# A change to a kernel

A Trainium2 kernel in Tile. Each change is traced through the code before it is run; then its result is given, and at the end why.

## The inputs

The reference program's inputs, by name, type and shape:

~~~text
x: float32 [64, 128, 256]
ctx_1024: float32 [64, 128, 256]
L0_xattn_Wq: float32 [256, 16]
L0_xattn_bq: float32 [16]
L0_xattn_Wout: float32 [256, 256]
L0_xattn_bout: float32 [256]
L0_ffn_w_gate: float32 [704, 256]
L0_ffn_w_up: float32 [704, 256]
L0_ffn_w_down: float32 [256, 704]
~~~

## The kernel

This version passes the check below.

~~~python
from contextlib import ExitStack
import numpy as np
import concourse.bass as bass
import concourse.bacc as bacc
import concourse.tile as tile
from concourse import mybir
from concourse.bass_utils import run_bass_kernel_spmd
from concourse.masks import make_identity
from concourse._compat import with_exitstack
F32 = mybir.dt.float32
F16 = mybir.dt.float16
BF16 = mybir.dt.bfloat16
I32 = mybir.dt.int32
I16 = mybir.dt.int16
U16 = mybir.dt.uint16
AF = mybir.ActivationFunctionType
ALU = mybir.AluOpType
AX = mybir.AxisListType
PSUM = bass.MemoryType.PSUM
P = 128
D = 256
NF = 704
NB = NF // 16
XB = D // 16
EPS = 1e-5
TINY = 1e-12
XS = 1024.0
MAGIC_PAT = 1.5 * 2.0**29
MAGIC_HALF = 1.5 * 2.0**22
NEG = -3.0e38
@with_exitstack
def xattn_ffn(ctx: ExitStack, tc: tile.TileContext, x, cx, wqx, wqc, bq, wo, bo, wgu, wd, out):
    nc = tc.nc
    PE, V, A, G, SP = nc.tensor, nc.vector, nc.scalar, nc.gpsimd, nc.sync
    const = ctx.enter_context(tc.tile_pool(name="const", bufs=1))
    res = ctx.enter_context(tc.tile_pool(name="res", bufs=1))
    X = [res.tile([P, 4, D], F32, name=f"X{q}") for q in range(16)]
    WgH = res.tile([P, 2, 11, P], F16, name="WgH")
    WgL = res.tile([P, 2, 11, P], F16, name="WgL")
    WdH = res.tile([P, 2, 11, P], F16, name="WdH")
    WdL = res.tile([P, 2, 6, P], F16, name="WdL")
    O = [res.tile([P, D], F32, name=f"O{g}") for g in range(4)]
    mO = res.tile([P, 4], F32, name="mO")
    mv = [res.tile([P, 4, 2], F32, name=f"mv{q}") for q in range(16)]
    ident = const.tile([P, P], F32, name="ident")
    make_identity(nc, ident)
    ones = const.tile([P, P], F32, name="ones")
    V.memset(ones, 1.0)
    c_half = const.tile([P, 1], F32, name="c_half")
    V.memset(c_half, 0.5)
    c_eps = const.tile([P, 1], F32, name="c_eps")
    V.memset(c_eps, EPS)
    pidx = const.tile([P, 1], I32, name="pidx")
    G.iota(pidx, pattern=[[0, 1]], base=0, channel_multiplier=1)
    bits_i = const.tile([P, 7], I32, name="bits_i")
    bits = const.tile([P, 7], U16, name="bits")
    for k in range(7):
        V.tensor_single_scalar(bits_i[:, k : k + 1], pidx, 64 >> k, ALU.bitwise_and)
    V.tensor_copy(bits, bits_i)
    gscale = const.tile([P, 1], F32, name="gscale")
    dscale = const.tile([P, 1], F32, name="dscale")
    hscale = const.tile([P, 1], F32, name="hscale")
    ug = const.tile([P, 1], F32, name="ug")
    ud = const.tile([P, 1], F32, name="ud")
    def skew(W):
        for k in range(7):
            s = 64 >> k
            n = P + s - 1
            V.copy_predicated(W[:, 0:n], bits[:, k : k + 1].broadcast_to([P, n]), W[:, s : s + n])
    def snap(y, k16, c, a):
        V.tensor_scalar(c, k16, 0.25, -0.125, ALU.mult, ALU.add)
        V.tensor_scalar(a.bitcast(I16), c.bitcast(I16), MAGIC_PAT, MAGIC_PAT, ALU.add, ALU.subtract)
        V.tensor_scalar(y, a, MAGIC_HALF, MAGIC_HALF, ALU.add, ALU.subtract)
    with ExitStack() as ph1:
        wp = ph1.enter_context(tc.tile_pool(name="wp", bufs=1))
        wt2 = ph1.enter_context(tc.tile_pool(name="wt2", bufs=2))
        cxp = ph1.enter_context(tc.tile_pool(name="cxp", bufs=2))
        xp = ph1.enter_context(tc.tile_pool(name="xp", bufs=2))
        ps_t = ph1.enter_context(tc.tile_pool(name="ps_t", bufs=2, space=PSUM))
        ps_q = ph1.enter_context(tc.tile_pool(name="ps_q", bufs=2, space=PSUM))
        ps_m = ph1.enter_context(tc.tile_pool(name="ps_m", bufs=2, space=PSUM))
        Wg = wp.tile([P, 11, D], F32, name="Wg")
        Wdn = wp.tile([P, 2, NF], F32, name="Wdn")
        Wqx = wp.tile([P, 2, 32], F32, name="Wqx")
        Wqc = wp.tile([P, 2, 32], F32, name="Wqc")
        Bq = wp.tile([P, 1], F32, name="Bq")
        Wo = wp.tile([P, 2, D], F32, name="Wo")
        Bo = wp.tile([P, D], F32, name="Bo")
        SP.dma_start(Wg, wgu)
        SP.dma_start(Wdn, wd)
        SP.dma_start(Wqx, wqx)
        SP.dma_start(Wqc, wqc)
        SP.dma_start(Bq, bq)
        for q in range(16):
            SP.dma_start(X[q], x[:, q])
        ctiles = []
        for j in range(4):
            for kt in range(2):
                t = cxp.tile([P, 4, 512], F32, tag="ct", name=f"ct{j}_{kt}")
                SP.dma_start(t, cx[kt, :, j])
                ctiles.append(t)
        SP.dma_start(Wo, wo)
        SP.dma_start(Bo, bo.partition_broadcast(P))
        sg = wp.tile([P, 11, XB], F32, name="sg")
        rg = wp.tile([P, 11, XB], F32, name="rg")
        V.tensor_reduce(sg, Wg.rearrange("p r (j b) -> p r b j", b=XB), AX.X, ALU.max, apply_absolute_value=True)
        V.tensor_scalar(sg, sg, 1.0 / 6.0, TINY, ALU.mult, ALU.max)
        V.reciprocal(rg, sg)
        sd = wp.tile([P, 2, NB], F32, name="sd")
        rd = wp.tile([P, 2, NB], F32, name="rd")
        V.tensor_reduce(sd, Wdn.rearrange("p r (j b) -> p r b j", b=NB), AX.X, ALU.max, apply_absolute_value=True)
        V.tensor_scalar(sd, sd, 1.0 / 6.0, TINY, ALU.mult, ALU.max)
        V.reciprocal(rd, sd)
        st3 = wp.tile([P, 3], F32, name="st3")
        V.tensor_reduce(st3[:, 0:1], sg.rearrange("p r b -> p (r b)"), AX.X, ALU.max)
        V.tensor_reduce(st3[:, 1:2], sd.rearrange("p r b -> p (r b)"), AX.X, ALU.max)
        sq = wp.tile([P, 11, XB], F32, name="sq")
        V.tensor_tensor(sq, sg, sg, ALU.mult)
        rown = wp.tile([P, 11], F32, name="rown")
        V.tensor_reduce(rown, sq, AX.X, ALU.add)
        V.tensor_reduce(st3[:, 2:3], rown, AX.X, ALU.max)
        dg = wp.tile([P, 3, P], F32, name="dg")
        for k in range(3):
            V.tensor_scalar(dg[:, k], ident, st3[:, k : k + 1], None, ALU.mult)
        pm = ps_m.tile([P, 512], F32, tag="m", name="pm_w")
        PE.matmul(pm[:, 0 : 3 * P], ones, dg.rearrange("p k n -> p (k n)"), start=True, stop=True)
        gm = wp.tile([P, 3], F32, name="gm")
        V.tensor_reduce(gm, pm[:, 0 : 3 * P].rearrange("p (k n) -> p k n", n=P), AX.X, ALU.max)
        V.tensor_scalar(gm[:, 2:3], gm[:, 2:3], 1024.0 * 576.0, None, ALU.mult)
        p2 = wp.tile([P, 3], F32, name="p2")
        V.tensor_single_scalar(p2.bitcast(I32), gm.bitcast(I32), 0x7F800000, ALU.bitwise_and)
        ip2 = wp.tile([P, 3], F32, name="ip2")
        V.reciprocal(ip2, p2)
        V.tensor_scalar(gscale, ip2[:, 0:1], 4096.0, None, ALU.mult)
        V.tensor_scalar(dscale, ip2[:, 1:2], 4096.0, None, ALU.mult)
        V.tensor_scalar(hscale, ip2[:, 2:3], 16384.0, None, ALU.mult)
        V.tensor_scalar(ug, p2[:, 0:1], 1.0 / (4096.0 * XS), None, ALU.mult)
        V.tensor_scalar(ud, p2[:, 1:2], p2[:, 2:3], 1.0 / (4096.0 * 16384.0), ALU.mult, ALU.mult)
        V.tensor_scalar(sg, sg, gscale, None, ALU.mult)
        V.tensor_scalar(sd, sd, dscale, None, ALU.mult)
        HgN = wp.tile([P, 2, 11, P], F16, name="HgN")
        LgN = wp.tile([P, 2, 11, P], F16, name="LgN")
        HdN = wp.tile([P, 2, 2 * NF], F16, name="HdN")
        LdN = wp.tile([P, 2, 6 * P], F16, name="LdN")
        G.memset(LdN[:, :, NF : 6 * P], 0.0)
        def wchunk(w4, s3, r3, nb, hi, lo, name):
            R = w4.shape[1]
            n = R * w4.shape[2]
            sh = [P, R, 16, nb]
            z = w4.rearrange("p r n -> p (r n)")
            k16 = wt2.tile([P, 1408], I16, tag="k", name=f"wk{name}")[:, 0:n]
            c = wt2.tile([P, 1408], BF16, tag="c", name=f"wc{name}")[:, 0:n]
            y = c
            wv = z
            def v4(t):
                return t.rearrange("p (r j b) -> p r j b", r=R, b=nb)
            for r in range(R):
                G.tensor_tensor(
                    v4(z)[:, r],
                    w4[:, r].rearrange("p (j b) -> p j b", b=nb),
                    r3[:, r].unsqueeze(1).broadcast_to([P, 16, nb]),
                    ALU.mult,
                )
            A.activation(k16, z, AF.Identity, bias=c_half, scale=4.0)
            snap(y, k16, c, c)
            V.tensor_tensor(v4(wv), v4(y), s3.unsqueeze(2).broadcast_to(sh), ALU.mult)
            hi(wv)
            lo(wv)
        for i, (a0, a1) in enumerate(((0, 4), (4, 8), (8, 11))):
            R = a1 - a0
            def vhi(t):
                return t[:, :, a0:a1, :].rearrange("p h c n -> p c h n")
            def wv4(t):
                return t.rearrange("p (c h n) -> p c h n", c=R, n=P)
            wchunk(
                Wg[:, a0:a1],
                sg[:, a0:a1],
                rg[:, a0:a1],
                XB,
                lambda t: A.copy(vhi(HgN), wv4(t)),
                lambda t: V.tensor_tensor(vhi(LgN), wv4(t), vhi(HgN), ALU.subtract),
                f"g{i}",
            )
        def dv(t):
            return t.rearrange("p (r n) -> p r n", n=NF)
        def dhi(t):
            A.copy(HdN[:, :, 0:NF], dv(t))
            A.copy(HdN[:, :, NF : 2 * NF], dv(t))
        wchunk(
            Wdn,
            sd,
            rd,
            NB,
            dhi,
            lambda t: V.tensor_tensor(LdN[:, :, 0:NF], dv(t), HdN[:, :, 0:NF], ALU.subtract),
            "d",
        )
        SP.dma_start_transpose(WgH.rearrange("p h c n -> p (h c) n"), HgN.rearrange("p h c n -> p (h c n)"))
        SP.dma_start_transpose(WgL.rearrange("p h c n -> p (h c) n"), LgN.rearrange("p h c n -> p (h c n)"))
        SP.dma_start_transpose(WdH.rearrange("p h c n -> p (h c) n"), HdN.rearrange("p h n -> p (h n)"))
        SP.dma_start_transpose(WdL.rearrange("p h c n -> p (h c) n"), LdN.rearrange("p h n -> p (h n)"))
        qT = wp.tile([P, 16, 16, 8], F32, name="qT")
        kT = wp.tile([P, 16, P], F32, name="kT")
        Vn = wp.tile([P, 4, 16, 16], F32, name="Vn")
        for hq in range(4):
            xTs = []
            for g in range(4):
                q = hq * 4 + g
                bst = xp.tile([P, 4, 6], F32, tag="bst", name=f"bst{q}")
                for i in range(4):
                    V.bn_stats(bst[:, i], X[q][:, i])
                for i in range(4):
                    V.bn_aggr(mv[q][:, i], bst[:, i])
                sd1 = xp.tile([P, 4], F32, tag="sd1", name=f"sd1_{q}")
                A.activation(sd1, mv[q][:, :, 1], AF.Sqrt, bias=c_eps)
                rs1 = xp.tile([P, 4], F32, tag="rs1", name=f"rs1_{q}")
                V.reciprocal(rs1, sd1)
                pt = ps_t.tile([P, 2, 512], F32, tag="t", name=f"pt{q}")
                for i in range(4):
                    xn = xp.tile([P, D], F32, tag="xn", bufs=6, name=f"xn{q}_{i}")
                    G.tensor_scalar(xn, X[q][:, i], mv[q][:, i, 0:1], rs1[:, i : i + 1], ALU.subtract, ALU.mult)
                    for kt in range(2):
                        PE.transpose(pt[:, kt, i * P : (i + 1) * P], xn[:, kt * P : (kt + 1) * P], ident)
                xT = xp.tile([P, 2, 512], F32, tag="xT", bufs=4, name=f"xT{q}")
                A.copy(xT, pt)
                xTs.append(xT)
            pq = ps_q.tile([P, 512], F32, tag="q", name=f"pq{hq}")
            for kt in range(2):
                for g in range(4):
                    PE.matmul(
                        pq[32 * g : 32 * g + 32],
                        Wqx[:, kt],
                        xTs[g][:, kt],
                        start=(kt == 0),
                        stop=(kt == 1),
                        tile_position=(0, 32 * g),
                        skip_group_check=True,
                    )
            A.activation(qT[:, 4 * hq : 4 * hq + 4].rearrange("p h b r -> p (h b r)"), pq, AF.Identity, bias=Bq)
        pg = ps_m.tile([P, 512], F32, tag="m", name="pg")[:, 0:P]
        for j in range(4):
            pk = ps_q.tile([P, 512], F32, tag="q", name=f"pk{j}")
            for kt in range(2):
                for g in range(4):
                    PE.matmul(
                        pk[32 * g : 32 * g + 32],
                        Wqc[:, kt],
                        ctiles[2 * j + kt][:, g],
                        start=(kt == 0),
                        stop=(kt == 1),
                        tile_position=(0, 32 * g),
                        skip_group_check=True,
                    )
            A.activation(kT[:, 4 * j : 4 * j + 4].rearrange("p b t -> p (b t)"), pk, AF.Identity, bias=Bq)
            for i in range(4):
                b = 4 * j + i
                PE.matmul(pg, kT[:, b], qT[:, :, b, :], start=(b == 0), stop=(b == 15))
            pv = ps_m.tile([P, 4, P], F32, tag="m", name=f"pv{j}")
            for i in range(4):
                PE.transpose(pv[:, i], kT[:, 4 * j + i], ident)
            V.tensor_copy(
                Vn[:, :, 4 * j : 4 * j + 4, :].rearrange("p g b c -> p b g c"),
                pv.rearrange("p b (g c) -> p b g c", c=32)[:, :, :, 0:16],
            )
        W = wp.tile([P, 2 * P], F32, name="Wcor")
        V.tensor_copy(W.rearrange("p (a s) -> p a s", a=2), pg.unsqueeze(1).broadcast_to([P, 2, P]))
        skew(W)
        pc = ps_q.tile([P, 512], F32, tag="q", name="pc")[:, 0:P]
        PE.matmul(pc, ones, W[:, 0:P], start=True, stop=True)
        C = wp.tile([P, P], F32, name="C")
        C2 = wp.tile([P, P], F32, name="C2")
        C3 = wp.tile([P, P], F32, name="C3")
        V.tensor_copy(C, pc)
        ma = wp.tile([P, 8], F32, name="ma")
        mb = wp.tile([P, 8], F32, name="mb")
        V.max(ma, C)
        nbias = wp.tile([P, 1], F32, name="nbias")
        V.tensor_scalar(nbias, ma[:, 0:1], -1.0 / 1024.0, None, ALU.mult)
        E = wp.tile([P, P], F32, name="E")
        A.activation(E, C, AF.Exp, bias=nbias, scale=1.0 / 1024.0)
        V.match_replace(C2, ma, C, NEG)
        V.max(mb, C2)
        V.memset(mb[:, 4:8], NEG)
        V.match_replace(C3, mb, C2, NEG)
        V.tensor_tensor(C2, C, C3, ALU.not_equal)
        E2 = wp.tile([P, P], F32, name="E2")
        es = wp.tile([P, 1], F32, name="es")
        V.tensor_tensor(E2, E, C2, ALU.mult)
        V.tensor_reduce(es, E2, AX.X, ALU.add)
        V.reciprocal(es, es)
        M = wp.tile([P, 2 * P], F32, name="M")
        V.tensor_scalar(
            M.rearrange("p (a s) -> p a s", a=2), E2.unsqueeze(1).broadcast_to([P, 2, P]), es, None, ALU.mult
        )
        skew(M)
        R3 = xp.tile([P, 1024], F32, tag="xT", bufs=4, name="R3")
        pr = ps_t.tile([P, 2, 512], F32, tag="t", name="pr")
        Vf = Vn.rearrange("p g b c -> p (g b c)")
        for k in range(2):
            PE.matmul(pr[:, k], M[:, 0:P], Vf[:, k * 512 : (k + 1) * 512], start=True, stop=True)
        for k in range(2):
            A.copy(R3[:, k * 512 : (k + 1) * 512], pr[:, k])
        for g in range(4):
            po = ps_q.tile([P, 512], F32, tag="q", name=f"po{g}")[:, 0:D]
            R3v = R3[:, g * D : (g + 1) * D].rearrange("p (m e) -> p e m", e=2)
            for e in range(2):
                PE.matmul(po, R3v[:, e], Wo[:, e], start=(e == 0), stop=(e == 1))
            V.tensor_tensor(O[g], po, Bo, ALU.add)
            V.tensor_reduce(mO[:, g : g + 1], O[g], AX.X, ALU.add)
        V.tensor_scalar(mO, mO, 1.0 / D, None, ALU.mult)
    xs = ctx.enter_context(tc.tile_pool(name="xs", bufs=2))
    hs = ctx.enter_context(tc.tile_pool(name="hs", bufs=2))
    ps_g = ctx.enter_context(tc.tile_pool(name="ps_g", bufs=2, space=PSUM))
    ps_d = ctx.enter_context(tc.tile_pool(name="ps_d", bufs=2, space=PSUM))
    xTm = {}
    def x_steps(q, i0, nt):
        g = q % 4
        sh = [P, nt, XB]
        Xq = X[q][:, i0 : i0 + nt]
        nm = f"{q}_{i0}"
        n = nt * D
        def tl(shape, dt, tag, full, **kw):
            t = xs.tile(full, dt, tag=tag, name=f"{tag}_{nm}", **kw)
            return t
        neg = tl(None, F32, "neg", [P, 4])[:, 0:nt]
        ssq = tl(None, F32, "ssq", [P, 4])[:, 0:nt]
        cc = tl(None, F32, "cc", [P, 4, D])[:, 0:nt]
        junk = tl(None, BF16, "junk", [P, D])
        am = tl(None, F32, "am", [P, 4, XB])[:, 0:nt]
        y0 = tl(None, F32, "y0", [P, 4])[:, 0:nt]
        t0 = tl(None, F32, "t0", [P, 4])[:, 0:nt]
        rz = tl(None, F32, "rz", [P, 4, XB])[:, 0:nt]
        shb = tl(None, BF16, "shb", [P, 4, XB])[:, 0:nt]
        s16 = tl(None, F16, "s16", [P, 2, 4, XB])[:, :, 0:nt]
        z = tl(None, F32, "z", [P, 4, D])[:, 0:nt]
        k16 = tl(None, I16, "k16", [P, 4, D])[:, 0:nt]
        c = tl(None, BF16, "c", [P, 4, D])[:, 0:nt]
        a = tl(None, BF16, "a", [P, 4, D])[:, 0:nt]
        y = tl(None, BF16, "y", [P, 4, D])[:, 0:nt]
        hl = tl(None, F16, "xhl", [P, 4, 2, D])[:, 0:nt]
        xT = tl(None, F16, "xT", [P, 4, 4, P])[:, 0:nt]
        def s1():
            G.tensor_tensor(Xq, Xq, O[g].unsqueeze(1).broadcast_to([P, nt, D]), ALU.add)
            V.tensor_scalar(neg, mv[q][:, i0 : i0 + nt, 0], mO[:, g : g + 1], -1.0, ALU.add, ALU.mult)
            for i in range(nt):
                A.activation(cc[:, i], Xq[:, i], AF.Identity, bias=neg[:, i : i + 1])
                A.activation(junk, Xq[:, i], AF.Square, bias=neg[:, i : i + 1], accum_out=ssq[:, i : i + 1])
        def s2():
            V.tensor_reduce(am, cc.rearrange("p t (j b) -> p t b j", b=XB), AX.X, ALU.max, apply_absolute_value=True)
            V.tensor_scalar(ssq, ssq, 1.0 / D, EPS, ALU.mult, ALU.add)
            V.tensor_single_scalar(y0.bitcast(I32), ssq.bitcast(I32), 1, ALU.logical_shift_right)
            V.tensor_scalar(y0.bitcast(I32), y0.bitcast(I32), -1.0, float(0x5F3759DF), ALU.mult, ALU.add)
            for _ in range(3):
                G.tensor_tensor(t0, y0, y0, ALU.mult)
                G.tensor_tensor(t0, t0, ssq, ALU.mult)
                G.tensor_scalar(t0, t0, -0.5, 1.5, ALU.mult, ALU.add)
                G.tensor_tensor(y0, y0, t0, ALU.mult)
        def s3():
            yb = y0.unsqueeze(2).broadcast_to(sh)
            V.scalar_tensor_tensor(am, am, XS / 6.0, yb, ALU.mult, ALU.mult)
            V.tensor_scalar(am, am, XS * TINY, None, ALU.max)
            V.reciprocal(rz, am)
            V.scalar_tensor_tensor(rz, rz, XS, yb, ALU.mult, ALU.mult)
            A.copy(shb, am)
            A.copy(s16[:, 0], shb)
            V.tensor_tensor(s16[:, 1], am, s16[:, 0], ALU.subtract)
            for i in range(nt):
                G.tensor_tensor(
                    z[:, i].rearrange("p (j b) -> p j b", b=XB),
                    cc[:, i].rearrange("p (j b) -> p j b", b=XB),
                    rz[:, i].unsqueeze(1).broadcast_to([P, 16, XB]),
                    ALU.mult,
                )
        def s4():
            A.activation(k16, z, AF.Identity, bias=c_half, scale=4.0)
            snap(y, k16, c, a)
            for e in range(2):
                V.tensor_tensor(
                    hl[:, :, e].rearrange("p t (j b) -> p t j b", b=XB),
                    y.rearrange("p t (j b) -> p t j b", b=XB),
                    s16[:, e].unsqueeze(2).broadcast_to([P, nt, 16, XB]),
                    ALU.mult,
                )
            SP.dma_start_transpose(xT.rearrange("p t k n -> p (t k) n"), hl.rearrange("p t e n -> p (t e n)"))
            for i in range(nt):
                xTm[q * 4 + i0 + i] = xT[:, i]
        return [s1, s2, s3, s4]
    WgHf = WgH.rearrange("p h c n -> p h (c n)")
    WgLf = WgL.rearrange("p h c n -> p h (c n)")
    NG = 2 * NF
    chunks = ((0, 512), (512, 1024), (1024, NG))
    hst = {}
    def h_a(t):
        pg = ps_g.tile([P, 1536], F32, tag="gu", name=f"gu{t}")
        xT = xTm.pop(t)
        for c0, c1 in chunks:
            ops = [(0, WgHf, 0), (1, WgHf, 1), (0, WgLf, 0), (1, WgLf, 1), (2, WgHf, 0), (3, WgHf, 1)]
            for n, (b, w, k) in enumerate(ops):
                PE.matmul(pg[:, c0:c1], xT[:, b], w[:, k, c0:c1], start=(n == 0), stop=(n == 5))
        g = hs.tile([P, NF], F32, tag="g", name=f"g{t}")
        A.activation(g, pg[:, 0:NF], AF.Silu, scale=ug)
        h = hs.tile([P, NF], F32, tag="h", name=f"h{t}")
        V.scalar_tensor_tensor(h, pg[:, NF:NG], ug, g, ALU.mult, ALU.mult)
        s = hs.tile([P, NB], F32, tag="s", name=f"s{t}")
        r = hs.tile([P, NB], F32, tag="r", name=f"r{t}")
        shb = hs.tile([P, NB], BF16, tag="shb", name=f"shb{t}")
        s16 = hs.tile([P, 2, NB], F16, tag="s16", name=f"s16{t}")
        V.tensor_reduce(s, h.rearrange("p (j b) -> p b j", b=NB), AX.X, ALU.max, apply_absolute_value=True)
        V.tensor_scalar(s, s, 1.0 / 6.0, TINY, ALU.mult, ALU.max)
        V.reciprocal(r, s)
        A.activation(shb, s, AF.Copy, scale=hscale)
        A.copy(s16[:, 0], shb)
        V.scalar_tensor_tensor(s16[:, 1], s, hscale, s16[:, 0], ALU.mult, ALU.subtract)
        z = hs.tile([P, NF], F32, tag="z", name=f"z{t}")
        G.tensor_tensor(
            z.rearrange("p (j b) -> p j b", b=NB),
            h.rearrange("p (j b) -> p j b", b=NB),
            r.unsqueeze(1).broadcast_to([P, 16, NB]),
            ALU.mult,
        )
        hst[t] = (z, s16)
    def h_b(t):
        z, s16 = hst.pop(t)
        k16 = hs.tile([P, NF], I16, tag="k16", name=f"hk{t}")
        c = hs.tile([P, NF], BF16, tag="c", name=f"hc{t}")
        a = hs.tile([P, NF], BF16, tag="a", name=f"ha{t}")
        y = hs.tile([P, NF], BF16, tag="y", name=f"hy{t}")
        hl = hs.tile([P, 2, NF], F16, tag="hl", name=f"hl{t}")
        hT = hs.tile([P, 11, P], F16, tag="hT", name=f"hT{t}", bufs=3)
        A.activation(k16, z, AF.Identity, bias=c_half, scale=4.0)
        snap(y, k16, c, a)
        V.tensor_tensor(
            hl.rearrange("p e (j b) -> p e j b", b=NB),
            y.rearrange("p (j b) -> p j b", b=NB).unsqueeze(1).broadcast_to([P, 2, 16, NB]),
            s16.unsqueeze(2).broadcast_to([P, 2, 16, NB]),
            ALU.mult,
        )
        SP.dma_start_transpose(hT, hl.rearrange("p e n -> p (e n)"))
        hst[t] = hT
    def h_c(t):
        hT = hst.pop(t)
        pd = ps_d.tile([P, 512], F32, tag="d", name=f"pd{t}")[:, 0:D]
        for b in range(11):
            PE.matmul(pd, hT[:, b], WdH[:, :, b], start=(b == 0), stop=False)
        for b in range(5):
            PE.matmul(pd, hT[:, b], WdL[:, :, b], start=False, stop=False)
        PE.matmul(pd, hT[0:64, 5], WdL[0:64, :, 5], start=False, stop=True)
        q, i = divmod(t, 4)
        V.scalar_tensor_tensor(X[q][:, i], pd, ud, X[q][:, i], ALU.mult, ALU.add)
        SP.dma_start(out[:, q, i], X[q][:, i])
    for st in x_steps(0, 0, 1):
        st()
    for st in x_steps(0, 1, 3):
        st()
    pend = []
    for t in range(64 + 3):
        if t < 64:
            if t % 4 == 0 and t // 4 + 1 < 16:
                pend = x_steps(t // 4 + 1, 0, 4)
            h_a(t)
            if pend:
                pend.pop(0)()
        if 0 <= t - 1 < 64:
            h_b(t - 1)
        if 0 <= t - 3 < 64:
            h_c(t - 3)
_PERM_D = np.arange(D).reshape(XB, 16).T.reshape(-1)
_PERM_F = np.arange(NF).reshape(NB, 16).T.reshape(-1)
def kernel(
    x,
    ctx_1024,
    L0_xattn_Wq,
    L0_xattn_bq,
    L0_xattn_Wout,
    L0_xattn_bout,
    L0_ffn_w_gate,
    L0_ffn_w_up,
    L0_ffn_w_down,
):
    f = lambda a: np.asarray(a)
    x, cx, wq, bq = f(x), f(ctx_1024), f(L0_xattn_Wq), f(L0_xattn_bq)
    wo, bo = f(L0_xattn_Wout), f(L0_xattn_bout)
    wg, wu, wd = f(L0_ffn_w_gate), f(L0_ffn_w_up), f(L0_ffn_w_down)
    c = np.ascontiguousarray
    x_l = c(
        x.reshape(4, 16, 4, 4, 8, XB, 16).transpose(1, 4, 2, 0, 3, 6, 5).reshape(P, 16, 4, D)
    )
    cx_l = c(cx.reshape(4, 4, 512, 2, P).transpose(3, 4, 1, 0, 2))
    def padq(w):
        z = np.zeros((P, 2, 32), w.dtype)
        z[:, :, :16] = w.reshape(2, P, 16).transpose(1, 0, 2)
        return z
    wqx_l = padq(wq[_PERM_D])
    wqc_l = padq(wq)
    bq_l = np.zeros((4, 32), bq.dtype)
    bq_l[:, :16] = bq
    bq_l = bq_l.reshape(P, 1)
    rev = (-np.arange(P)) % P
    wo_l = c(wo[:, _PERM_D].reshape(2, P, D)[:, rev].transpose(1, 0, 2))
    bo_l = c(bo[_PERM_D])
    wgu = np.concatenate([wg[_PERM_F], wu[_PERM_F]], 0)[:, _PERM_D]
    wgu_l = c(wgu.reshape(11, P, D).transpose(1, 0, 2))
    wd_l = c(wd[_PERM_D][:, _PERM_F].reshape(2, P, NF).transpose(1, 0, 2))
    arrs = {
        "x": x_l,
        "cx": cx_l,
        "wqx": wqx_l,
        "wqc": wqc_l,
        "bq": bq_l,
        "wo": wo_l,
        "bo": bo_l,
        "wgu": wgu_l,
        "wd": wd_l,
    }
    nc = bacc.Bacc("TRN2", target_bir_lowering=False, num_devices=1)
    aps = {
        k: nc.dram_tensor(f"in_{k}_dram", v.shape, mybir.dt.from_np(v.dtype), kind="ExternalInput").ap()
        for k, v in arrs.items()
    }
    y = nc.dram_tensor("out_0_dram", (P, 16, 4, D), F32, kind="ExternalOutput").ap()
    with tile.TileContext(nc) as tc:
        xattn_ffn(tc, out=y, **aps)
    r = run_bass_kernel_spmd(nc, [{f"in_{k}_dram": v for k, v in arrs.items()}], core_ids=[0])
    o = r.results[0]["out_0_dram"]
    o = o.reshape(16, 8, 4, 4, 4, 16, XB).transpose(3, 0, 2, 4, 1, 6, 5).reshape(64, 128, D)
    return c(o)
~~~

## The check

Each version is built for the chip and then run in the instruction-level simulator with its race detector on. The run must end, and the outputs must be finite and agree with the reference within bounds. A version can fail by a data race, a semaphore race, a deadlock, NaN or inf, wrong values, a read of memory that it has not written, or a refusal by the build. The simulator fills memory that was never written with NaN and refuses most reads of bytes that still belong to an earlier tile. Tile gives a tile its slot at its first write; tiles of one tag take their slots in the order in which the code first writes them, while other ready work may be reordered; a deadlock over slots is found when the kernel is built. The race detector takes semaphore waits and drains, with what follows from them, as order. Queue order serves between TensorE's matmuls and transposes, except in the row-tile case below; on another engine it does not order a compute instruction's write after an earlier compute instruction's read, whatever the distance. It also counts as data races, when nothing orders them, two engines on one PSUM bank and 32-partition quadrant, reads included; two matmuls from different row tiles of one tiling mode into one bank and quadrant; and two Pool instructions in which different Q7 cores both read or both write the same 16 partitions, the cores being counted from each operand's start partition. A wait on an engine's compute instruction covers its earlier compute instructions. Most reads of SBUF or PSUM bytes last written under another tensor's name are refused, padding included.

## Change 1, to the kernel above

~~~diff
--- before.py
+++ after.py
@@ -26,7 +26,7 @@
 TINY = 1e-12
 XS = 1024.0
 MAGIC_PAT = 1.5 * 2.0**29
-MAGIC_HALF = 1.5 * 2.0**22
+MAGIC_TWO = 1.5 * 2.0**24
 NEG = -3.0e38
 @with_exitstack
 def xattn_ffn(ctx: ExitStack, tc: tile.TileContext, x, cx, wqx, wqc, bq, wo, bo, wgu, wd, out):
@@ -48,6 +48,8 @@
     V.memset(ones, 1.0)
     c_half = const.tile([P, 1], F32, name="c_half")
     V.memset(c_half, 0.5)
+    c_mhalf = const.tile([P, 1], F32, name="c_mhalf")
+    V.memset(c_mhalf, -0.5)
     c_eps = const.tile([P, 1], F32, name="c_eps")
     V.memset(c_eps, EPS)
     pidx = const.tile([P, 1], I32, name="pidx")
@@ -59,7 +61,8 @@
     V.tensor_copy(bits, bits_i)
     gscale = const.tile([P, 1], F32, name="gscale")
     dscale = const.tile([P, 1], F32, name="dscale")
-    hscale = const.tile([P, 1], F32, name="hscale")
+    htiny = const.tile([P, 1], F32, name="htiny")
+    uh = const.tile([P, 1], F32, name="uh")
     ug = const.tile([P, 1], F32, name="ug")
     ud = const.tile([P, 1], F32, name="ud")
     def skew(W):
@@ -67,10 +70,10 @@
             s = 64 >> k
             n = P + s - 1
             V.copy_predicated(W[:, 0:n], bits[:, k : k + 1].broadcast_to([P, n]), W[:, s : s + n])
-    def snap(y, k16, c, a):
-        V.tensor_scalar(c, k16, 0.25, -0.125, ALU.mult, ALU.add)
-        V.tensor_scalar(a.bitcast(I16), c.bitcast(I16), MAGIC_PAT, MAGIC_PAT, ALU.add, ALU.subtract)
-        V.tensor_scalar(y, a, MAGIC_HALF, MAGIC_HALF, ALU.add, ALU.subtract)
+    def snap1(c):
+        V.tensor_scalar(c.bitcast(I16), c.bitcast(I16), MAGIC_PAT, MAGIC_PAT, ALU.add, ALU.subtract)
+    def snap2(c):
+        V.tensor_scalar(c, c, MAGIC_TWO, MAGIC_TWO, ALU.add, ALU.subtract)
     with ExitStack() as ph1:
         wp = ph1.enter_context(tc.tile_pool(name="wp", bufs=1))
         wt2 = ph1.enter_context(tc.tile_pool(name="wt2", bufs=2))
@@ -104,12 +107,12 @@
         sg = wp.tile([P, 11, XB], F32, name="sg")
         rg = wp.tile([P, 11, XB], F32, name="rg")
         V.tensor_reduce(sg, Wg.rearrange("p r (j b) -> p r b j", b=XB), AX.X, ALU.max, apply_absolute_value=True)
-        V.tensor_scalar(sg, sg, 1.0 / 6.0, TINY, ALU.mult, ALU.max)
+        V.tensor_scalar(sg, sg, 1.0 / 24.0, TINY / 4.0, ALU.mult, ALU.max)
         V.reciprocal(rg, sg)
         sd = wp.tile([P, 2, NB], F32, name="sd")
         rd = wp.tile([P, 2, NB], F32, name="rd")
         V.tensor_reduce(sd, Wdn.rearrange("p r (j b) -> p r b j", b=NB), AX.X, ALU.max, apply_absolute_value=True)
-        V.tensor_scalar(sd, sd, 1.0 / 6.0, TINY, ALU.mult, ALU.max)
+        V.tensor_scalar(sd, sd, 1.0 / 24.0, TINY / 4.0, ALU.mult, ALU.max)
         V.reciprocal(rd, sd)
         st3 = wp.tile([P, 3], F32, name="st3")
         V.tensor_reduce(st3[:, 0:1], sg.rearrange("p r b -> p (r b)"), AX.X, ALU.max)
@@ -126,16 +129,17 @@
         PE.matmul(pm[:, 0 : 3 * P], ones, dg.rearrange("p k n -> p (k n)"), start=True, stop=True)
         gm = wp.tile([P, 3], F32, name="gm")
         V.tensor_reduce(gm, pm[:, 0 : 3 * P].rearrange("p (k n) -> p k n", n=P), AX.X, ALU.max)
-        V.tensor_scalar(gm[:, 2:3], gm[:, 2:3], 1024.0 * 576.0, None, ALU.mult)
+        V.tensor_scalar(gm[:, 2:3], gm[:, 2:3], 1024.0 * 576.0 * 16.0, None, ALU.mult)
         p2 = wp.tile([P, 3], F32, name="p2")
         V.tensor_single_scalar(p2.bitcast(I32), gm.bitcast(I32), 0x7F800000, ALU.bitwise_and)
         ip2 = wp.tile([P, 3], F32, name="ip2")
         V.reciprocal(ip2, p2)
-        V.tensor_scalar(gscale, ip2[:, 0:1], 4096.0, None, ALU.mult)
-        V.tensor_scalar(dscale, ip2[:, 1:2], 4096.0, None, ALU.mult)
-        V.tensor_scalar(hscale, ip2[:, 2:3], 16384.0, None, ALU.mult)
-        V.tensor_scalar(ug, p2[:, 0:1], 1.0 / (4096.0 * XS), None, ALU.mult)
-        V.tensor_scalar(ud, p2[:, 1:2], p2[:, 2:3], 1.0 / (4096.0 * 16384.0), ALU.mult, ALU.mult)
+        V.tensor_scalar(gscale, ip2[:, 0:1], 1024.0, None, ALU.mult)
+        V.tensor_scalar(dscale, ip2[:, 1:2], 1024.0, None, ALU.mult)
+        V.tensor_scalar(ug, p2[:, 0:1], 1.0 / (1024.0 * XS), None, ALU.mult)
+        V.tensor_scalar(uh, ug, ip2[:, 2:3], 16384.0, ALU.mult, ALU.mult)
+        V.tensor_scalar(htiny, ip2[:, 2:3], 16384.0 * TINY / 4.0, None, ALU.mult)
+        V.tensor_scalar(ud, p2[:, 1:2], p2[:, 2:3], 1.0 / (1024.0 * 16384.0), ALU.mult, ALU.mult)
         V.tensor_scalar(sg, sg, gscale, None, ALU.mult)
         V.tensor_scalar(sd, sd, dscale, None, ALU.mult)
         HgN = wp.tile([P, 2, 11, P], F16, name="HgN")
@@ -146,7 +150,6 @@
         def wchunk(w4, s3, r3, nb, hi, lo, name):
             R = w4.shape[1]
             n = R * w4.shape[2]
-            sh = [P, R, 16, nb]
             z = w4.rearrange("p r n -> p (r n)")
             k16 = wt2.tile([P, 1408], I16, tag="k", name=f"wk{name}")[:, 0:n]
             c = wt2.tile([P, 1408], BF16, tag="c", name=f"wc{name}")[:, 0:n]
@@ -161,9 +164,12 @@
                     r3[:, r].unsqueeze(1).broadcast_to([P, 16, nb]),
                     ALU.mult,
                 )
-            A.activation(k16, z, AF.Identity, bias=c_half, scale=4.0)
-            snap(y, k16, c, c)
-            V.tensor_tensor(v4(wv), v4(y), s3.unsqueeze(2).broadcast_to(sh), ALU.mult)
+            A.activation(k16, z, AF.Identity, bias=c_half)
+            A.activation(c, k16, AF.Identity, bias=c_mhalf)
+            snap1(c)
+            snap2(c)
+            for r in range(R):
+                G.tensor_tensor(v4(wv)[:, r], v4(y)[:, r], s3[:, r].unsqueeze(1).broadcast_to([P, 16, nb]), ALU.mult)
             hi(wv)
             lo(wv)
         for i, (a0, a1) in enumerate(((0, 4), (4, 8), (8, 11))):
@@ -215,10 +221,15 @@
                 A.activation(sd1, mv[q][:, :, 1], AF.Sqrt, bias=c_eps)
                 rs1 = xp.tile([P, 4], F32, tag="rs1", name=f"rs1_{q}")
                 V.reciprocal(rs1, sd1)
+                nb1 = xp.tile([P, 4], F32, tag="nb1", name=f"nb1_{q}")
+                V.scalar_tensor_tensor(nb1, mv[q][:, :, 0], -1.0, rs1, ALU.mult, ALU.mult)
                 pt = ps_t.tile([P, 2, 512], F32, tag="t", name=f"pt{q}")
                 for i in range(4):
                     xn = xp.tile([P, D], F32, tag="xn", bufs=6, name=f"xn{q}_{i}")
-                    G.tensor_scalar(xn, X[q][:, i], mv[q][:, i, 0:1], rs1[:, i : i + 1], ALU.subtract, ALU.mult)
+                    if i % 2:
+                        V.tensor_scalar(xn, X[q][:, i], mv[q][:, i, 0:1], rs1[:, i : i + 1], ALU.subtract, ALU.mult)
+                    else:
+                        A.activation(xn, X[q][:, i], AF.Identity, bias=nb1[:, i : i + 1], scale=rs1[:, i : i + 1])
                     for kt in range(2):
                         PE.transpose(pt[:, kt, i * P : (i + 1) * P], xn[:, kt * P : (kt + 1) * P], ident)
                 xT = xp.tile([P, 2, 512], F32, tag="xT", bufs=4, name=f"xT{q}")
@@ -312,158 +323,277 @@
     hs = ctx.enter_context(tc.tile_pool(name="hs", bufs=2))
     ps_g = ctx.enter_context(tc.tile_pool(name="ps_g", bufs=2, space=PSUM))
     ps_d = ctx.enter_context(tc.tile_pool(name="ps_d", bufs=2, space=PSUM))
+    ctx.enter_context(tc.manual_schedule())
     xTm = {}
     def x_steps(q, i0, nt):
         g = q % 4
         sh = [P, nt, XB]
         Xq = X[q][:, i0 : i0 + nt]
-        nm = f"{q}_{i0}"
-        n = nt * D
-        def tl(shape, dt, tag, full, **kw):
-            t = xs.tile(full, dt, tag=tag, name=f"{tag}_{nm}", **kw)
-            return t
-        neg = tl(None, F32, "neg", [P, 4])[:, 0:nt]
-        ssq = tl(None, F32, "ssq", [P, 4])[:, 0:nt]
-        cc = tl(None, F32, "cc", [P, 4, D])[:, 0:nt]
-        junk = tl(None, BF16, "junk", [P, D])
-        am = tl(None, F32, "am", [P, 4, XB])[:, 0:nt]
-        y0 = tl(None, F32, "y0", [P, 4])[:, 0:nt]
-        t0 = tl(None, F32, "t0", [P, 4])[:, 0:nt]
-        rz = tl(None, F32, "rz", [P, 4, XB])[:, 0:nt]
-        shb = tl(None, BF16, "shb", [P, 4, XB])[:, 0:nt]
-        s16 = tl(None, F16, "s16", [P, 2, 4, XB])[:, :, 0:nt]
-        z = tl(None, F32, "z", [P, 4, D])[:, 0:nt]
-        k16 = tl(None, I16, "k16", [P, 4, D])[:, 0:nt]
-        c = tl(None, BF16, "c", [P, 4, D])[:, 0:nt]
-        a = tl(None, BF16, "a", [P, 4, D])[:, 0:nt]
-        y = tl(None, BF16, "y", [P, 4, D])[:, 0:nt]
-        hl = tl(None, F16, "xhl", [P, 4, 2, D])[:, 0:nt]
-        xT = tl(None, F16, "xT", [P, 4, 4, P])[:, 0:nt]
-        def s1():
+        T = {}
+        def tl(dt, tag, full, **kw):
+            return xs.tile(full, dt, tag=tag, name=f"{tag}_{q}_{i0}", **kw)
+        def new(key, dt, full, **kw):
+            T[key] = tl(dt, key, full, **kw)[:, 0:nt]
+            return T[key]
+        def add():
             G.tensor_tensor(Xq, Xq, O[g].unsqueeze(1).broadcast_to([P, nt, D]), ALU.add)
-            V.tensor_scalar(neg, mv[q][:, i0 : i0 + nt, 0], mO[:, g : g + 1], -1.0, ALU.add, ALU.mult)
-            for i in range(nt):
-                A.activation(cc[:, i], Xq[:, i], AF.Identity, bias=neg[:, i : i + 1])
-                A.activation(junk, Xq[:, i], AF.Square, bias=neg[:, i : i + 1], accum_out=ssq[:, i : i + 1])
-        def s2():
-            V.tensor_reduce(am, cc.rearrange("p t (j b) -> p t b j", b=XB), AX.X, ALU.max, apply_absolute_value=True)
-            V.tensor_scalar(ssq, ssq, 1.0 / D, EPS, ALU.mult, ALU.add)
-            V.tensor_single_scalar(y0.bitcast(I32), ssq.bitcast(I32), 1, ALU.logical_shift_right)
-            V.tensor_scalar(y0.bitcast(I32), y0.bitcast(I32), -1.0, float(0x5F3759DF), ALU.mult, ALU.add)
-            for _ in range(3):
-                G.tensor_tensor(t0, y0, y0, ALU.mult)
-                G.tensor_tensor(t0, t0, ssq, ALU.mult)
-                G.tensor_scalar(t0, t0, -0.5, 1.5, ALU.mult, ALU.add)
-                G.tensor_tensor(y0, y0, t0, ALU.mult)
-        def s3():
-            yb = y0.unsqueeze(2).broadcast_to(sh)
-            V.scalar_tensor_tensor(am, am, XS / 6.0, yb, ALU.mult, ALU.mult)
-            V.tensor_scalar(am, am, XS * TINY, None, ALU.max)
-            V.reciprocal(rz, am)
-            V.scalar_tensor_tensor(rz, rz, XS, yb, ALU.mult, ALU.mult)
-            A.copy(shb, am)
-            A.copy(s16[:, 0], shb)
-            V.tensor_tensor(s16[:, 1], am, s16[:, 0], ALU.subtract)
-            for i in range(nt):
+        def neg():
+            V.tensor_scalar(
+                new("neg", F32, [P, 4]), mv[q][:, i0 : i0 + nt, 0], mO[:, g : g + 1], -1.0, ALU.add, ALU.mult
+            )
+            new("ssq", F32, [P, 4])
+            new("cc", F32, [P, 4, D])
+        def cen(i):
+            return lambda: A.activation(T["cc"][:, i], Xq[:, i], AF.Identity, bias=T["neg"][:, i : i + 1])
+        def var(i):
+            def f():
+                junk = tl(BF16, "junk", [P, D])
+                A.activation(junk, T["cc"][:, i], AF.Square, accum_out=T["ssq"][:, i : i + 1])
+            return f
+        def amax():
+            V.tensor_reduce(
+                new("am", F32, [P, 4, XB]),
+                T["cc"].rearrange("p t (j b) -> p t b j", b=XB),
+                AX.X,
+                ALU.max,
+                apply_absolute_value=True,
+            )
+        def nr0():
+            new("y0", F32, [P, 4])
+            new("t0", F32, [P, 4])
+            V.tensor_scalar(T["ssq"], T["ssq"], 1.0 / D, EPS, ALU.mult, ALU.add)
+        def nr1():
+            V.tensor_single_scalar(T["y0"].bitcast(I32), T["ssq"].bitcast(I32), 1, ALU.logical_shift_right)
+        def nr2():
+            y = T["y0"].bitcast(I32)
+            V.tensor_scalar(y, y, -1.0, float(0x5F3759DF), ALU.mult, ALU.add)
+        def nra():
+            V.scalar_tensor_tensor(T["t0"], T["y0"], -0.5, T["y0"], ALU.mult, ALU.mult)
+        def nrb():
+            V.tensor_tensor(T["t0"], T["t0"], T["ssq"], ALU.mult)
+        def nrc():
+            V.scalar_tensor_tensor(T["y0"], T["t0"], 1.5, T["y0"], ALU.add, ALU.mult)
+        def yb():
+            return T["y0"].unsqueeze(2).broadcast_to(sh)
+        def sc1():
+            V.scalar_tensor_tensor(T["am"], T["am"], XS / 24.0, yb(), ALU.mult, ALU.mult)
+        def sc2():
+            V.tensor_scalar(T["am"], T["am"], XS * TINY / 4.0, None, ALU.max)
+        def rec():
+            V.reciprocal(new("rz", F32, [P, 4, XB]), T["am"])
+        def rzs():
+            V.scalar_tensor_tensor(T["rz"], T["rz"], XS, yb(), ALU.mult, ALU.mult)
+        def sh1():
+            A.copy(new("shb", BF16, [P, 4, XB]), T["am"])
+        def sh2():
+            T["s16"] = tl(F16, "s16", [P, 2, 4, XB])[:, :, 0:nt]
+            A.copy(T["s16"][:, 0], T["shb"])
+        def slo():
+            V.tensor_tensor(T["s16"][:, 1], T["am"], T["s16"][:, 0], ALU.subtract)
+        def zz(i):
+            def f():
+                if i == 0:
+                    new("z", F32, [P, 4, D])
                 G.tensor_tensor(
-                    z[:, i].rearrange("p (j b) -> p j b", b=XB),
-                    cc[:, i].rearrange("p (j b) -> p j b", b=XB),
-                    rz[:, i].unsqueeze(1).broadcast_to([P, 16, XB]),
+                    T["z"][:, i].rearrange("p (j b) -> p j b", b=XB),
+                    T["cc"][:, i].rearrange("p (j b) -> p j b", b=XB),
+                    T["rz"][:, i].unsqueeze(1).broadcast_to([P, 16, XB]),
                     ALU.mult,
                 )
-        def s4():
-            A.activation(k16, z, AF.Identity, bias=c_half, scale=4.0)
-            snap(y, k16, c, a)
-            for e in range(2):
+            return f
+        def kk():
+            A.activation(new("k", I16, [P, 4, D]), T["z"], AF.Identity, bias=c_half)
+        def ck():
+            A.activation(new("c", BF16, [P, 4, D]), T["k"], AF.Identity, bias=c_mhalf)
+        def hl(e):
+            def f():
+                if e == 0:
+                    new("xhl", F16, [P, 4, 2, D])
                 V.tensor_tensor(
-                    hl[:, :, e].rearrange("p t (j b) -> p t j b", b=XB),
-                    y.rearrange("p t (j b) -> p t j b", b=XB),
-                    s16[:, e].unsqueeze(2).broadcast_to([P, nt, 16, XB]),
+                    T["xhl"][:, :, e].rearrange("p t (j b) -> p t j b", b=XB),
+                    T["c"].rearrange("p t (j b) -> p t j b", b=XB),
+                    T["s16"][:, e].unsqueeze(2).broadcast_to([P, nt, 16, XB]),
                     ALU.mult,
                 )
-            SP.dma_start_transpose(xT.rearrange("p t k n -> p (t k) n"), hl.rearrange("p t e n -> p (t e n)"))
-            for i in range(nt):
-                xTm[q * 4 + i0 + i] = xT[:, i]
-        return [s1, s2, s3, s4]
+                if e == 1:
+                    xT = tl(F16, "xT", [P, 4, 4, P], bufs=3)[:, 0:nt]
+                    SP.dma_start_transpose(
+                        xT.rearrange("p t k n -> p (t k) n"), T["xhl"].rearrange("p t e n -> p (t e n)")
+                    )
+                    for i in range(nt):
+                        xTm[q * 4 + i0 + i] = xT[:, i]
+            return f
+        h1 = list(range(0, (nt + 1) // 2))
+        h2 = list(range((nt + 1) // 2, nt))
+        nrl = [nra, nrb, nrc] * 3
+        return [
+            {"G": [add], "V": [neg]},
+            {"A": [cen(i) for i in h1] + [var(i) for i in h1]},
+            {"A": [cen(i) for i in h2] + [var(i) for i in h2]},
+            {"V": [nr0, nr1, nr2, amax] + nrl[:4]},
+            {"V": nrl[4:] + [sc1, sc2, rec, rzs], "A": [sh1, sh2]},
+            {"V": [slo], "G": [zz(i) for i in h1]},
+            {"G": [zz(i) for i in h2]},
+            {"A": [kk, ck]},
+            {"V": [lambda: snap1(T["c"]), lambda: snap2(T["c"])]},
+            {"V": [hl(0)]},
+            {"V": [hl(1)]},
+        ]
     WgHf = WgH.rearrange("p h c n -> p h (c n)")
     WgLf = WgL.rearrange("p h c n -> p h (c n)")
     NG = 2 * NF
     chunks = ((0, 512), (512, 1024), (1024, NG))
-    hst = {}
-    def h_a(t):
+    H = {}
+    def hv(t):
+        return t.rearrange("p (j b) -> p j b", b=NB)
+    def hnew(t, key, dt, shape, **kw):
+        H[t][key] = hs.tile(shape, dt, tag=key, name=f"{key}{t}", **kw)
+        return H[t][key]
+    def a_pe(t):
         pg = ps_g.tile([P, 1536], F32, tag="gu", name=f"gu{t}")
         xT = xTm.pop(t)
         for c0, c1 in chunks:
             ops = [(0, WgHf, 0), (1, WgHf, 1), (0, WgLf, 0), (1, WgLf, 1), (2, WgHf, 0), (3, WgHf, 1)]
             for n, (b, w, k) in enumerate(ops):
                 PE.matmul(pg[:, c0:c1], xT[:, b], w[:, k, c0:c1], start=(n == 0), stop=(n == 5))
-        g = hs.tile([P, NF], F32, tag="g", name=f"g{t}")
-        A.activation(g, pg[:, 0:NF], AF.Silu, scale=ug)
-        h = hs.tile([P, NF], F32, tag="h", name=f"h{t}")
-        V.scalar_tensor_tensor(h, pg[:, NF:NG], ug, g, ALU.mult, ALU.mult)
-        s = hs.tile([P, NB], F32, tag="s", name=f"s{t}")
-        r = hs.tile([P, NB], F32, tag="r", name=f"r{t}")
-        shb = hs.tile([P, NB], BF16, tag="shb", name=f"shb{t}")
-        s16 = hs.tile([P, 2, NB], F16, tag="s16", name=f"s16{t}")
-        V.tensor_reduce(s, h.rearrange("p (j b) -> p b j", b=NB), AX.X, ALU.max, apply_absolute_value=True)
-        V.tensor_scalar(s, s, 1.0 / 6.0, TINY, ALU.mult, ALU.max)
-        V.reciprocal(r, s)
-        A.activation(shb, s, AF.Copy, scale=hscale)
-        A.copy(s16[:, 0], shb)
-        V.scalar_tensor_tensor(s16[:, 1], s, hscale, s16[:, 0], ALU.mult, ALU.subtract)
-        z = hs.tile([P, NF], F32, tag="z", name=f"z{t}")
+        H[t] = {"pg": pg}
+    def a_silu(t):
+        A.activation(hnew(t, "g", F32, [P, NF]), H[t]["pg"][:, 0:NF], AF.Silu, scale=ug)
+    def a_mul(t):
+        d = H[t]
+        V.scalar_tensor_tensor(hnew(t, "h", F32, [P, NF]), d["pg"][:, NF:NG], uh, d["g"], ALU.mult, ALU.mult)
+    def a_max(t):
+        V.tensor_reduce(
+            hnew(t, "s", F32, [P, NB]),
+            H[t]["h"].rearrange("p (j b) -> p b j", b=NB),
+            AX.X,
+            ALU.max,
+            apply_absolute_value=True,
+        )
+    def a_sc(t):
+        V.tensor_scalar(H[t]["s"], H[t]["s"], 1.0 / 24.0, htiny, ALU.mult, ALU.max)
+    def a_rec(t):
+        V.reciprocal(hnew(t, "r", F32, [P, NB]), H[t]["s"])
+    def a_z(t):
+        d = H[t]
         G.tensor_tensor(
-            z.rearrange("p (j b) -> p j b", b=NB),
-            h.rearrange("p (j b) -> p j b", b=NB),
-            r.unsqueeze(1).broadcast_to([P, 16, NB]),
+            hv(hnew(t, "hz", F32, [P, NF])), hv(d["h"]), d["r"].unsqueeze(1).broadcast_to([P, 16, NB]), ALU.mult
+        )
+    def a_sh1(t):
+        A.copy(hnew(t, "hsb", BF16, [P, NB]), H[t]["s"])
+    def a_sh2(t):
+        A.copy(hnew(t, "hs16", F16, [P, 2, NB])[:, 0], H[t]["hsb"])
+    def b_k(t):
+        A.activation(hnew(t, "hk", I16, [P, NF]), H[t]["hz"], AF.Identity, bias=c_half)
+    def b_c(t):
+        A.activation(hnew(t, "hc", BF16, [P, NF]), H[t]["hk"], AF.Identity, bias=c_mhalf)
+    def b_slo(t):
+        V.tensor_tensor(H[t]["hs16"][:, 1], H[t]["s"], H[t]["hs16"][:, 0], ALU.subtract)
+    def b_hl(t):
+        d = H[t]
+        hl = hnew(t, "hl", F16, [P, 2, NF])
+        V.tensor_tensor(
+            hl.rearrange("p e (j b) -> p e j b", b=NB),
+            hv(d["hc"]).unsqueeze(1).broadcast_to([P, 2, 16, NB]),
+            d["hs16"].unsqueeze(2).broadcast_to([P, 2, 16, NB]),
             ALU.mult,
         )
-        hst[t] = (z, s16)
-    def h_b(t):
-        z, s16 = hst.pop(t)
-        k16 = hs.tile([P, NF], I16, tag="k16", name=f"hk{t}")
-        c = hs.tile([P, NF], BF16, tag="c", name=f"hc{t}")
-        a = hs.tile([P, NF], BF16, tag="a", name=f"ha{t}")
-        y = hs.tile([P, NF], BF16, tag="y", name=f"hy{t}")
-        hl = hs.tile([P, 2, NF], F16, tag="hl", name=f"hl{t}")
-        hT = hs.tile([P, 11, P], F16, tag="hT", name=f"hT{t}", bufs=3)
-        A.activation(k16, z, AF.Identity, bias=c_half, scale=4.0)
-        snap(y, k16, c, a)
-        V.tensor_tensor(
-            hl.rearrange("p e (j b) -> p e j b", b=NB),
-            y.rearrange("p (j b) -> p j b", b=NB).unsqueeze(1).broadcast_to([P, 2, 16, NB]),
-            s16.unsqueeze(2).broadcast_to([P, 2, 16, NB]),
-            ALU.mult,
-        )
-        SP.dma_start_transpose(hT, hl.rearrange("p e n -> p (e n)"))
-        hst[t] = hT
-    def h_c(t):
-        hT = hst.pop(t)
-        pd = ps_d.tile([P, 512], F32, tag="d", name=f"pd{t}")[:, 0:D]
+        SP.dma_start_transpose(hnew(t, "hT", F16, [P, 11, P], bufs=4), hl.rearrange("p e n -> p (e n)"))
+    def c_pe(t):
+        hT = H[t]["hT"]
+        H[t]["pd"] = pd = ps_d.tile([P, 512], F32, tag="d", name=f"pd{t}")[:, 0:D]
         for b in range(11):
             PE.matmul(pd, hT[:, b], WdH[:, :, b], start=(b == 0), stop=False)
         for b in range(5):
             PE.matmul(pd, hT[:, b], WdL[:, :, b], start=False, stop=False)
         PE.matmul(pd, hT[0:64, 5], WdL[0:64, :, 5], start=False, stop=True)
+    def c_ev(t):
+        A.activation(hnew(t, "ev", F32, [P, D]), H[t]["pd"], AF.Copy, scale=ud)
+    def c_out(t):
         q, i = divmod(t, 4)
-        V.scalar_tensor_tensor(X[q][:, i], pd, ud, X[q][:, i], ALU.mult, ALU.add)
+        G.tensor_tensor(X[q][:, i], X[q][:, i], H.pop(t)["ev"], ALU.add)
         SP.dma_start(out[:, q, i], X[q][:, i])
-    for st in x_steps(0, 0, 1):
-        st()
-    for st in x_steps(0, 1, 3):
-        st()
-    pend = []
-    for t in range(64 + 3):
-        if t < 64:
-            if t % 4 == 0 and t // 4 + 1 < 16:
-                pend = x_steps(t // 4 + 1, 0, 4)
-            h_a(t)
-            if pend:
-                pend.pop(0)()
-        if 0 <= t - 1 < 64:
-            h_b(t - 1)
-        if 0 <= t - 3 < 64:
-            h_c(t - 3)
+    s0 = x_steps(0, 0, 1)
+    s1 = x_steps(0, 1, 3)
+    for pair in zip(s0, s1):
+        for st in pair:
+            for e in ("G", "V", "A") if "G" in st and "V" not in st else ("V", "G", "A"):
+                for f in st.get(e, ()):
+                    f()
+    plan = {}
+    NS = 11
+    for q in range(1, 16):
+        t1 = max(4 * q - 3, 2)
+        t0 = max(0, t1 - NS + 1)
+        for n, st in enumerate(x_steps(q, 0, 4)):
+            plan.setdefault(t0 + n * (t1 - t0) // (NS - 1), []).append(st)
+    NT = 64
+    LC = 3
+    for t in range(NT + LC):
+        new = t < NT
+        old = 1 <= t <= NT
+        if new:
+            a_pe(t)
+        if t >= LC:
+            c_pe(t - LC)
+        steps = plan.get(t, ())
+        xv, xa, xg = [], [], []
+        if t < 3:
+            tail = list(steps)
+        else:
+            tail = []
+            for st in steps:
+                xv += st.get("V", [])
+                xa += st.get("A", [])
+                xg += st.get("G", [])
+        def fill(n=1):
+            for _ in range(n):
+                if xv:
+                    xv.pop(0)()
+        if new:
+            a_silu(t)
+        if old:
+            b_k(t - 1)
+            b_c(t - 1)
+        if new:
+            a_mul(t)
+        if old:
+            b_slo(t - 1)
+        fill()
+        if new:
+            a_max(t)
+        if old:
+            snap1(H[t - 1]["hc"])
+        if new:
+            a_sc(t)
+        fill()
+        if old:
+            snap2(H[t - 1]["hc"])
+        if new:
+            a_rec(t)
+            a_z(t)
+        fill()
+        if old:
+            b_hl(t - 1)
+        for f in xa[:4]:
+            f()
+        if new:
+            a_sh1(t)
+        if t >= LC:
+            c_ev(t - LC)
+        if new:
+            a_sh2(t)
+        for f in xa[4:]:
+            f()
+        if t >= LC:
+            c_out(t - LC)
+        for f in xg:
+            f()
+        fill(99)
+        for st in tail:
+            for e in ("V", "G", "A"):
+                for f in st.get(e, ()):
+                    f()
 _PERM_D = np.arange(D).reshape(XB, 16).T.reshape(-1)
 _PERM_F = np.arange(NF).reshape(NB, 16).T.reshape(-1)
 def kernel(
~~~

### Trace

1. The diff in order.
   - Constants: `MAGIC_HALF` becomes `MAGIC_TWO`; `c_mhalf`, `htiny` and `uh` are new [P,1] tiles, and `hscale` goes.
   - `snap` splits into the in-place `snap1` and `snap2`.
   - Weight scales go from 1/6 to 1/24, with `gm`, `gscale`, `dscale`, `ug` and `ud` rescaled.
   - `wchunk`: k16 and c on ScalarE, and the scale product on Pool row by row.
   - Normalisation: `nb1` (tag, [P,4]); `xn` alternates VectorE and ScalarE.
   - Phase 2: `tc.manual_schedule()`; x work in 11 steps of closures over xs tags (bufs=2; xT bufs=3); h work in small functions; `ev` is new, hT gets bufs=4; `plan` spreads the steps over trips.

2. Does the grid survive the factor 4? Old c was 0.25k − 0.125 over ±6; new c is k − 0.5 over ±24, exactly four times larger. 24.5 fits bf16. `MAGIC_PAT` has ulp 64 on the bit pattern, so one mantissa bit remains whatever the binade. 1.5·2^24 has ulp 2, four times the former 0.5. The same grid results, times 4.

3. Do the scales cancel? sg is a quarter and its power of two p2 a quarter, so gscale = 1024·4·(old ip2) equals the old 4096·ip2. sg·gscale is then a quarter against a y four times larger. sq shrinks by 16 and `* 16.0` restores gm[2]. ug and ud keep their values. uh = ug·ip2[2]·16384 moves the former hscale into h, and htiny matches it. The Newton lines give t0 = −0.5·y0²·ssq, then (t0 + 1.5)·y0: the same formula. Numerically consistent.

4. Operands and writers: `htiny`, `uh` and `c_mhalf` are written before phase 2. `c_ev` reads PSUM on ScalarE, and `c_out` on Pool reads only SBUF (`ev`, `X`), which matters because the Trainium skill says Pool cannot access PSUM. nb1 = −mean·rs1 gives x·rs1 + nb1 on ScalarE, equal to the VectorE form. PSUM holds 2·3 + 2·1 = 8 banks. xs and hs lose the a and y tiles and gain one xT, one hT and two `ev`: no growth.

5. Prologue, q=0: `zip(s0, s1)` runs each step for (0,0,1), then (0,1,3). Step 0 has both G and V, so the order is V, G, A: neg, then add, and cen comes in step 1, after add. Step 4 runs V (sc1..rzs), then A (sh1, sh2). Both cc tiles are last read by zz in steps 5 and 6, inside the prologue. Two slots suffice here.

6. The plan, with `t0 + n * (t1 - t0) // 10`:
   - q=1: t1=2, t0=0. n=0..4 → trip 0; n=5..9 → trip 1; n=10 → trip 2.
   - q=2: t1=5, t0=0. n//2: 0,0,1,1,2,2,3,3,4,4,5.
   - q=3: t1=9, t0=0. 0,0,1,2,3,4,5,6,7,8,9.
   - q=4: t1=13, t0=3. One step per trip from 3; later q alike.

7. Which cc tiles are live in trip 0? `t < 3`, so the steps run as `tail`, q by q. q=1 step 1 first writes cc_1 (`cen`); q=2 step 1 first writes cc_2; q=3 step 1 first writes cc_3. `new("cc", F32, [P, 4, D])` uses xs with bufs=2. Slots: cc_0_0 → 0, cc_0_1 → 1, cc_1 → 0, cc_2 → 1, cc_3 needs 0 or 1. The last reads of cc_1 are the `zz` calls of q=1 steps 5 and 6, both in trip 1. The last read of cc_2 is zz(3) of q=2 step 6, trip 3. So the code's order asks for a third slot before either is released.

8. Could cc_3's first write simply wait until zz of q=1 runs on Pool? ScalarE holds `cen(0)` of q=3 at the end of trip 0. Behind it stands trip 1's `a_silu(1)`. Pool in trip 1 gets `a_z(1)` before the tail's zz of q=1. `a_z(1)` reads h(1) and r(1); `a_mul(1)` needs g from `a_silu(1)`. The chain is cen(q3) → release of cc_1 → zz(q1) on Pool → a_z(1) ahead of it → a_mul(1) → a_silu(1) → behind cen(q3) on ScalarE. ScalarE and Pool queues are strict FIFO by the Trainium skill, so the cycle closes if the issue order is the written one. `manual_schedule()` has no printed body; its name and the hand-ordered trips point to written order. A scheduler free to reorder could lift a_silu(1) past the blocked cen.

9. Do later q repeat this? cc_4 is first written at trip 4, after cc_2's last read in trip 3. For general q, cc is written at 4q−12 and last read at 4q−7, while cc of q+2 begins at 4q−4. Only q=3 collides. neg_3 replaces neg_1, whose last read is step 2 in trip 0, ahead of it in the code: clear. ssq_1 is last read in trip 0 as well.

10. Trips from 3 on split steps into xv, xa, xg, and `xa` runs before `xg`. Do two steps of one q share such a trip? q=2 at trip 3 holds step 6 (`zz(2)`, `zz(3)` on G) and step 7 (`kk`, `ck` on A). `for f in xa[:4]` issues kk first, which reads all of T["z"], with rows 2 and 3 not yet written; `for f in xg` writes them afterwards. The tracked dependency becomes write-after-read, so kk would read another tile's bytes or unwritten memory: a second fault, certain in the simulator if the build gets through. At trip 4, steps 8 and 9 are V only and ordered snap1, snap2, hl(0): sound.

11. Remaining tags: xT of q=2 (trip 5, bufs=3) follows xT_0_0, read at t=0. hT(T−1) at trip T follows c_pe(T−3), with four slots. pd is written by `c_pe` and read by `c_ev` in one trip. pg(t) follows a_mul(t−2). None of these blocks.

12. Ranking: two faults stand. The slot cycle over cc in trip 0 is found when the kernel is built, before any simulated read; the early read of z by kk in trip 3 would show only in the run. The first rests on written order being kept, which the printed call strongly suggests. The forecast is a deadlock over the cc slots, with an unwritten read as the alternative.

Verdict before the run: it deadlocks (chance of passing: 3 in 100).

### Result

The version deadlocked.

~~~text
DeadlockException: Deadlock detected!
Tile gu3_1423 (needed by I-1424, InstMatmult from kernel.py::458) is waiting for a slot of tag 'gu' of pool 'ps_g' (bufs=2); all of that tag's slots are held by gu1_1264, gu2_1346.
Tile cc_3_0_1256 (needed by I-1258, InstActivation from kernel.py::347) is waiting for a slot of tag 'cc' of pool 'xs' (bufs=2); all of that tag's slots are held by cc_1_0_1203, cc_2_0_1245.
If the tiles on a line above must be live at the same time, raise bufs= for their tag or give some of them another tag.
  line 651, in kernel: with tile.TileContext(nc) as tc:
~~~

## Trying a fix

Steps 7 and 8: cc_3_0 finds cc_1_0 and cc_2_0 in both slots, and gu3 waits behind gu1 and gu2. The plan's spacing needs repair, also for step 10's early `kk`. Likewise, from trip 3, `sh1` would copy `am` before `sc1` and `sc2` scale it.

~~~diff
--- before.py
+++ after.py
@@ -432,7 +432,7 @@
             {"A": [cen(i) for i in h2] + [var(i) for i in h2]},
             {"V": [nr0, nr1, nr2, amax] + nrl[:4]},
-            {"V": nrl[4:] + [sc1, sc2, rec, rzs], "A": [sh1, sh2]},
-            {"V": [slo], "G": [zz(i) for i in h1]},
-            {"G": [zz(i) for i in h2]},
+            {"V": nrl[4:] + [sc1, sc2, rec, rzs]},
+            {"G": [zz(i) for i in h1], "A": [sh1, sh2]},
+            {"V": [slo], "G": [zz(i) for i in h2]},
             {"A": [kk, ck]},
             {"V": [lambda: snap1(T["c"]), lambda: snap2(T["c"])]},
@@ -525,7 +525,6 @@
     for q in range(1, 16):
         t1 = max(4 * q - 3, 2)
-        t0 = max(0, t1 - NS + 1)
         for n, st in enumerate(x_steps(q, 0, 4)):
-            plan.setdefault(t0 + n * (t1 - t0) // (NS - 1), []).append(st)
+            plan.setdefault(max(0, t1 - NS + 1 + n), []).append(st)
     NT = 64
     LC = 3
~~~

Trip 0 now runs q=1 through step 8 before q=3 writes its `cc`, so a slot is free in written order. From trip 3 each q has one step per trip, and `kk` follows every `zz`. The copies of `am` follow its scaling, and `slo` follows both. No tile or buffer is added. The remaining risk is a fault in phase 1 or in the rescaled arithmetic that the deadlock hid; it looks small beside the closed order. Chance of passing: 88 in 100.

The patched version passed the check.

The run confirms the slots and the build; the patched version was not run on a chip. The patch cures the fault by written order. It gives up part of the spreading: trip 0 now carries 17 planned steps instead of 9. Neither hunk ran alone, so the move of `sh1`, `sh2` and `slo` is not proven necessary. A third `cc` buffer was another place to mend the slots, but would leave the early `kk`.

## Why change 1 failed

The deciding rule is the stated one that a slot is given at the first write, in code order. `manual_schedule()` has no printed body; the result fits its keeping the written order. Before the change, the loop planned one q at a time, in four stages called in turn over four trips, so one q's last `cc` read was written before the next q's first `cc` write.

Behind the deadlock stood a rule that no run tested alone: a dependency follows the written order, so a reader written ahead of its producer gets none on it. The lists of a trip break up a step or two steps of one q. Besides `kk`, this held for step 4: at q=3, trip 3, three `fill()` calls issue three of nine VectorE items before `sh1`, with `sc1` and `sc2` still behind.

On a chip. The build stops while the instructions are being ordered, so no program exists and nothing reaches a chip.

The trace in hindsight. Step 7 decided it; step 8 supplied the cycle and leaned on the unprinted body of `manual_schedule()`; the result fits its reading. Step 11's "None of these blocks" holds for what blocks first: gu3 waits only downstream of cc.

Step 10's second fault, `kk` ahead of `zz(2)` and `zz(3)` in trip 3, stands in the printed code (not run). The patched version lacks it: q=2 has step 7 in trip 2, after step 6 in trip 1.

Step 12 counted two faults and missed the early `sh1`. That one is no unwritten read: `slo` subtracts the same high part from the scaled `am`, so the two parts still add up to about the right scale, with lost precision.

To carry over. When hand-ordered pipeline steps are clamped to an early trip, list the first write and last read of each rotating tag there and count live tiles against bufs. If one more is needed, check whether the releasing read stands behind work that waits for the blocked engine. Where a trip's steps are split into lists by engine, also check that each producer is still written before its reader, within one step as well as between two.
